# A change to a kernel

A Trainium2 kernel in raw Bass. Each change is traced through the code before it is run; then its result is given, and at the end why.

## The inputs

The reference program's inputs, by name, type and shape:

~~~text
L0_attn_x: float32 [2, 2048, 256]
L0_attn_qkv_w: float32 [256, 768]
L0_attn_qkv_b: float32 [768]
L0_attn_w1_write: float32 [256, 64]
L0_attn_w2_write: float32 [256, 64]
L0_attn_w1_read: float32 [256, 64]
L0_attn_w2_read: float32 [256, 64]
L0_attn_geo_w: float32 [256, 256]
L0_attn_geo_b: float32 [256]
L0_attn_gate_w: float32 [256, 16]
L0_attn_gate_b: float32 [16]
L0_attn_inc_scale: float32 [16]
L0_attn_out_w: float32 [256, 256]
L0_attn_out_b: float32 [256]
L0_ffn_w_gate: int32 [768, 256]
L0_ffn_w_up: int32 [768, 256]
L0_ffn_w_down: int32 [256, 768]
~~~

## The kernel

This version passes the check below. Parts that the changes do not touch are left out, as marked.

~~~python
import concourse.bass as bass
from concourse import mybir
from contextlib import ExitStack
F32 = mybir.dt.float32
BF16 = mybir.dt.bfloat16
I32 = mybir.dt.int32
ALU = mybir.AluOpType
ACT = mybir.ActivationFunctionType
AX = mybir.AxisListType
P = 128
B, T, D, H = 2, 2048, 256, 16
DH = D // H
HID = 768
NK = D // P
CH = 512
NC = B * T // CH
CPB = T // CH
TT = CH // P
NPART = 3
PAIRS = [(0, 1), (0, 2), (0, 3), (1, 2), (1, 3), (2, 3)]
NCOMP = len(PAIRS)
J_SIGN = [1, -1, 1, 1, -1, 1]
SCALE_Q = float(DH) ** -0.5
SCALE_W = 1.0 / 127.0
EPS = 1e-5
MASKED = -1.0e38
GEO_SAFE = 60.0
GEO, DOT = 0, 1
ORDER = (1, 0)
HG = 4
NG = H // HG
PAIRS_IT = B * NG
ITEMS = 2 * PAIRS_IT
NKB = T // P
NQT = T // CH
Q_PARTS = [0, 0, 1, 1, 0, 2]
K_PARTS = [0, 1, 0, 1, 2, 0]
NROW = DH * len(Q_PARTS)
NROWM = NROW + 2
VW = 32
# ... lines 41 to 48 left out
STEPS = steps()
NSTEP = len(STEPS)
NEX = NSTEP * HG
FIRST_OF = {qt: min(s for s, x in enumerate(STEPS) if x[0] == qt) for qt in range(NQT)}
LAST_OF = {qt: max(s for s, x in enumerate(STEPS) if x[0] == qt) for qt in range(NQT)}
def place(s):
    (_, w0), (_, w1) = STEPS[s][1]
    second = CH if w0 + w1 > CH else w0
# ... lines 57 to 65 left out
MAXT = max_tiles()
NMT = len(MAXT)
NMX = NMT + 1
MT_STEP = NSTEP - 1
# ... lines 70 to 72 left out
    out, u, done = [], 0, 0
# ... lines 74 to 82 left out
_TWO = spread([s for s in range(NSTEP)] + [s for s in range(MT_STEP)] + [-1])
MAX_IN_DOT, MAX_IN_GEO = _TWO[:NSTEP], _TWO[NSTEP:]
MAX_IN_FIRST = spread([s for s in range(MT_STEP)] + [-1])
COUNT = (2, 1)
NO_MAXIMA = [[] for _ in range(NSTEP)]
MAX_BEFORE = sum(len(u) for u in MAX_IN_DOT)
def build(nc, xt, x, w_qk, b_qk, w_v, w_line, b_v, b_gate, inc, out_w, out_b, wg, wu, wd, out):
    ctx = ExitStack()
    with ctx:
        parts = nc.dram_tensor("parts", (2, 2, B, NPART, H * DH, T), BF16).ap()
        values = nc.dram_tensor("values", (ITEMS, P, NKB, HG * VW), F32).ap()
        heads = nc.dram_tensor("heads", (ITEMS, P, NKB, HG * DH), F32).ap()
        def sb(name, shape, dt=F32):
            return ctx.enter_context(nc.sbuf_tensor(name, shape, dt))
        ident = sb("ident", [P, P])
        ident16 = sb("ident16", [P, P], BF16)
        mask_kq = sb("mask_kq", [P, P], BF16)
        mask_qk = sb("mask_qk", [P, P], BF16)
        gate_z = sb("gate_z", [P, NC * TT, H])
        wide = sb("wide", [P, 1], I32)
        project(nc, xt, w_qk, b_qk, w_v, w_line, b_v, b_gate, inc, parts, values,
                ident, ident16, mask_kq, mask_qk, gate_z, wide)
        attend(nc, parts, values, heads, ident, ident16, mask_kq, mask_qk, wide)
        finish(nc, x, heads, gate_z, ident, out_w, out_b, wg, wu, wd, out)
def project(nc, xt, w_qk, b_qk, w_v, w_line, b_v, b_gate, inc, parts, values,
            ident, ident16, mask_kq, mask_qk, gate_z, wide):
    LN_WRITES = 1 + NCOMP
    LINKS = 7
    NR = 8
    LINE = 4 * H * 4
    NLN = TT * 2 * H
    with ExitStack() as ctx:
        def sb(name, shape, dt=F32):
            return ctx.enter_context(nc.sbuf_tensor(name, shape, dt))
        def pb(name, shape):
            return ctx.enter_context(nc.psum_tensor(name, shape, F32))
        def sem(name):
            return ctx.enter_context(nc.semaphore(name))
# ... lines 121 to 149 left out
        w_in = sem("w_in")
# ... lines 151 to 166 left out
        passed = sem("sp_passed1")
# ... lines 168 to 192 left out
            def load_x(c, par):
                q.wait_ge(rows_ready, (c - 2) * NR + 4)
                q.sem_inc(passed, 1)
                q.dma_start(xc[par][:, :, :], xt[c].rearrange("(k p) t -> p k t", p=P)).then_inc(x_in[par], 16)
# ... lines 197 to 431 left out
def attend(nc, parts, values, heads, ident, ident16, mask_kq, mask_qk, wide):
    with ExitStack() as ctx:
        def sb(name, shape, dt=F32):
            return ctx.enter_context(nc.sbuf_tensor(name, shape, dt))
        def pb(name, shape):
            return ctx.enter_context(nc.psum_tensor(name, shape, F32))
        def sem(name):
            return ctx.enter_context(nc.semaphore(name))
# ... lines 440 to 445 left out
        on = [sb(f"on{i}", [P, TT, HG * DH]) for i in range(2)]
# ... lines 447 to 455 left out
        ones_ready = sem("ones_ready")
# ... lines 457 to 468 left out
        passed = sem("sp_passed2")
# ... lines 470 to 528 left out
        def _(g):
            g.memset(negm[:, :], 0.0).then_inc(ones_ready, 1)
            for i in range(2):
                g.wait_ge(ones_ready, i + 1)
                g.memset(mp[i][:, :, :], MASKED).then_inc(ones_ready, 1)
            for i in range(3):
                g.wait_ge(ones_ready, i + 3)
                g.memset(ka[i][NROW:NROWM, :, :], 1.0).then_inc(ones_ready, 1)
        @block.tensor
        def _(pe):
# ... lines 539 to 663 left out
        def _(act):
            def item(it, head):
                for n in range(NEX):
                    s = n // HG
                    _, w = place(s)
                    act.wait_ge(ex_ready, it * NEX + n + 1)
                    if n % HG == 0 and not (head and s < 2):
                        act.wait_ge(pv_step, it * NSTEP + s - 1)
                    act.activation(prob[n % 8][:, 0:w], ex[:, n % 2, 0:w], ACT.Exp).then_inc(ex_done, 1)
            item(0, True)
            with act.Fori(1, ITEMS) as it:
                item(it, False)
# ... lines 676 to 711 left out
            def normalise(it, qt, head):
                v.wait_ge(tr_done, it * NQT + qt + 1)
                if not (head and qt < 2):
                    v.wait_ge(on_st[qt % 2], (it * (NQT // 2) + qt // 2) * 16)
                src = pv[:, qt % 2, :].rearrange("p (n w) -> p n w", w=VW)
                v.reciprocal(rz[:, :].unsqueeze(2), src[:, :, DH:DH + 1]).then_inc(rz_ready, 1)
                v.wait_ge(rz_ready, it * NQT + qt + 1)
                v.tensor_tensor(out=on[qt % 2][:, :, :].rearrange("p s (h d) -> p (s h) d", d=DH),
                                in0=src[:, :, 0:DH], in1=rz[:, :].unsqueeze(2).to_broadcast([P, TT * HG, DH]),
                                op=ALU.mult).then_inc(on_ready, 1)
# ... lines 722 to 750 left out
def finish(nc, x, heads, gate_z, ident, out_w, out_b, wg, wu, wd, out):
    NT = NC * TT
    NM = HID // P
    with ExitStack() as ctx:
        def sb(name, shape, dt=F32):
            return ctx.enter_context(nc.sbuf_tensor(name, shape, dt))
        def pb(name, shape):
            return ctx.enter_context(nc.psum_tensor(name, shape, F32))
        def sem(name):
            return ctx.enter_context(nc.semaphore(name))
        wo = sb("wo", [P, NK, D])
        ob = sb("ob", [P, D])
        wgi = sb("wgi", [P, NK, HID], I32)
        wui = sb("wui", [P, NK, HID], I32)
        wdi = sb("wdi", [P, NM, D], I32)
        wgf = sb("wgf", [P, NK, HID])
        wuf = sb("wuf", [P, NK, HID])
        wdf = sb("wdf", [P, NM, D])
        ez = sb("ez", [P, NT, H])
        gsum = sb("gsum", [P, NT])
        gate = sb("gate", [P, NT])
        omg = sb("omg", [P, NT])
        att = [[sb(f"att{a}_{i}", [P, TT, D]) for i in range(2)] for a in range(2)]
        xin = [sb(f"xin{i}", [P, TT, D]) for i in range(2)]
        mix = [sb(f"mix{i}", [P, TT, D]) for i in range(2)]
        ct = [sb(f"ct{i}", [P, NK, CH]) for i in range(2)]
        res = sb("res", [P, NT, D])
        rch = [sb(f"rch{i}", [P, TT, D]) for i in range(2)]
        stat = sb("stat", [P, TT, 6])
        mvc = sb("mvc", [P, TT, 2])
        mv = sb("mv", [P, NT, 2])
        std = sb("std", [P, NT])
        rstd = sb("rstd", [P, NT])
        sg = [sb(f"sg{i}", [P, CH]) for i in range(2)]
        ht = [sb(f"ht{i}", [P, NM, CH]) for i in range(2)]
        pt = pb("pt", [P, NK, CH])
        pg = [pb(f"pg{i}", [P, 2, CH]) for i in range(2)]
        po = [pb(f"po{i}", [P, CH]) for i in range(2)]
        w_in = sem("w_in3")
        att_in = [sem(f"att_in{i}") for i in range(2)]
        wf_ready = sem("wf_ready")
# ... lines 792 to 796 left out
        mix_ready = sem("mix_ready")
        pt_ready = sem("pt_ready")
        ct_ready = sem("ct_ready")
        po_ready = sem("po_ready")
        res_ready = sem("res_ready")
        kept = sem("kept")
        st_ready = sem("st_ready")
        mvc_ready = sem("mvc_ready")
        mv_ready = sem("mv_ready")
        std_ready = sem("std_ready")
        rstd_ready = sem("rstd_ready")
        y_ready = sem("y_ready")
        pg_ready = sem("pg_ready")
        sg_ready = sem("sg_ready")
        ht_ready = sem("ht_ready")
        o_ready = sem("o_ready")
        o_st = sem("o_st")
        passed = sem("sp_passed3")
        v_passed = sem("v_passed")
        block = ctx.enter_context(nc.Block())
        x_v = x.rearrange("(c t p) n -> c p t n", p=P, t=TT)
        out_v = out.rearrange("(c t p) n -> c p t n", p=P, t=TT)
        heads_v = heads[:, :, :, :].rearrange("(b g a) p k n -> a b g p k n", a=2, b=B)
        @block.sync
        def _(q):
            q.dma_start(wo[:, :, :], out_w.rearrange("(k p) n -> p k n", p=P)).then_inc(w_in, 16)
            q.dma_start(ob[:, :], out_b.partition_broadcast(P)).then_inc(w_in, 16)
            q.dma_start(wgi[:, :, :], wg.rearrange("(k p) n -> p k n", p=P)).then_inc(w_in, 16)
            q.dma_start(wui[:, :, :], wu.rearrange("(k p) n -> p k n", p=P)).then_inc(w_in, 16)
            q.dma_start(wdi[:, :, :], wd.rearrange("(k p) n -> p k n", p=P)).then_inc(w_in, 16)
            def load(c, par):
                for a in range(2):
                    for g in range(NG):
                        q.dma_start(att[a][par][:, :, g * HG * DH:(g + 1) * HG * DH],
                                    heads_v[a, c // CPB, g, :, bass.ds((c % CPB) * TT, TT), :])\
                         .then_inc(att_in[par], 16)
                q.dma_start(xin[par][:, :, :], x_v[c]).then_inc(att_in[par], 16)
            load(0, 0)
            load(1, 1)
            with q.Fori(1, NC // 2) as k:
                for par in range(2):
                    q.wait_ge(res_ready, (2 * k + par - 1) * TT)
                    q.sem_inc(passed, 1)
                    load(2 * k + par, par)
            with q.Fori(0, NC) as c:
                q.wait_ge(o_ready, (c + 1) * TT)
                q.sem_inc(passed, 1)
                q.dma_start(out_v[c], res[:, bass.ds(c * TT, TT), :]).then_inc(o_st, 16)
            q.wait_ge(o_st, NC * 16)
        @block.gpsimd
        def _(g):
            def keep(c, par, base):
                g.wait_ge(res_ready, (base + c + 1) * TT)
                g.tensor_copy(res[:, bass.ds(c * TT, TT), :], rch[par][:, :, :]).then_inc(kept, 1)
            g.wait_ge(w_in, 5 * 16)
            with g.Fori(0, NC // 2) as k:
                for par in range(2):
                    g.wait_ge(att_in[par], (k + 1) * 9 * 16)
# ... lines 855 to 857 left out
                    keep(2 * k + par, par, 0)
            with g.Fori(0, NC // 2) as k:
                for par in range(2):
                    keep(2 * k + par, par, NC)
        @block.tensor
        def _(pe):
            pe.wait_ge(w_in, 5 * 16)
            def transposes(src):
                for k in range(NK):
                    for tt in range(TT):
                        last = pe.transpose(pt[:, k, tt * P:(tt + 1) * P], src(tt, k), ident[:, :])
                last.then_inc(pt_ready, 1)
            def turn_mixed(c, par, head):
                pe.wait_ge(mix_ready, (c + 1) * TT)
                if not head:
                    pe.wait_ge(ct_ready, c)
                transposes(lambda tt, k: mix[par][:, tt, k * P:(k + 1) * P])
            def out_chunk(c, par, head):
                pe.wait_ge(ct_ready, c + 1)
                for tt in range(TT):
                    if not (head and tt < 2):
                        pe.wait_ge(res_ready, c * TT + tt - 1)
                    for k in range(NK):
                        last = pe.matmul(po[tt % 2][:, 0:D], ct[par][:, k, tt * P:(tt + 1) * P], wo[:, k, :],
                                         start=k == 0, stop=k == NK - 1)
                    last.then_inc(po_ready, 1)
            turn_mixed(0, 0, True)
            for c in range(2):
                turn_mixed(c + 1, 1 - c, False)
                out_chunk(c, c, c == 0)
            with pe.Fori(1, NC // 2 - 1) as k:
                for par in range(2):
                    turn_mixed(2 * k + par + 1, 1 - par, False)
                    out_chunk(2 * k + par, par, False)
            turn_mixed(NC - 1, 1, False)
            out_chunk(NC - 2, 0, False)
            out_chunk(NC - 1, 1, False)
            def turn_normed(c, par):
                pe.wait_ge(y_ready, (c + 1) * TT)
                pe.wait_ge(ct_ready, NC + c)
                transposes(lambda tt, k: mix[par][:, tt, k * P:(k + 1) * P])
            def hidden(c, par, head):
                pe.wait_ge(ct_ready, NC + c + 1)
                for m in range(NM):
                    if not (head and m < 2):
                        pe.wait_ge(ht_ready, c * NM + m - 1)
                    for i, w in enumerate((wgf, wuf)):
                        for k in range(NK):
                            last = pe.matmul(pg[m % 2][:, i, :], w[:, k, m * P:(m + 1) * P], ct[par][:, k, :],
                                             start=k == 0, stop=k == NK - 1)
                    last.then_inc(pg_ready, 1)
            def down(c, par):
                pe.wait_ge(ht_ready, (c + 1) * NM)
                for tt in range(TT):
                    pe.wait_ge(res_ready, NT + c * TT + tt - 1)
                    for m in range(NM):
                        last = pe.matmul(po[tt % 2][:, 0:D], ht[par][:, m, tt * P:(tt + 1) * P], wdf[:, m, :],
                                         start=m == 0, stop=m == NM - 1)
                    last.then_inc(po_ready, 1)
            turn_normed(0, 0)
            pe.wait_ge(wf_ready, 3)
            for c in range(2):
                hidden(c, c, c == 0)
                turn_normed(c + 1, 1 - c)
                down(c, c)
            with pe.Fori(1, NC // 2 - 1) as k:
                for par in range(2):
                    hidden(2 * k + par, par, False)
                    turn_normed(2 * k + par + 1, 1 - par)
                    down(2 * k + par, par)
            hidden(NC - 2, 0, False)
            turn_normed(NC - 1, 1)
            down(NC - 2, 0)
            hidden(NC - 1, 1, False)
            down(NC - 1, 1)
        @block.scalar
        def _(act):
            act.activation(ez[:, :, :], gate_z[:, :, :], ACT.Exp, scale=-1.0).then_inc(e_ready, 1)
            def columns(c, par, base, head):
                act.wait_ge(pt_ready, base + c + 1)
                if not head:
                    act.wait_ge(po_ready, (base + c - 1) * TT)
                act.activation(ct[par][:, :, :], pt[:, :, :], ACT.Copy).then_inc(ct_ready, 1)
            columns(0, 0, 0, True)
            columns(1, 1, 0, True)
            with act.Fori(1, NC // 2) as k:
                for par in range(2):
                    columns(2 * k + par, par, 0, False)
            def root(n):
                act.wait_ge(mv_ready, n * (NC + 1))
                act.activation(std[:, :], mv[:, :, 1], ACT.Sqrt).then_inc(std_ready, 1)
            root(1)
            def gates(c, head):
                for m in range(NM):
                    act.wait_ge(pg_ready, c * NM + m + 1)
                    if not (head and m < 2):
                        act.wait_ge(ht_ready, c * NM + m - 1)
                    act.activation(sg[m % 2][:, :], pg[m % 2][:, 0, :], ACT.Silu, scale=SCALE_W)\
                       .then_inc(sg_ready, 1)
            columns(0, 0, NC, False)
            for c in range(2):
                gates(c, c == 0)
                columns(c + 1, 1 - c, NC, False)
            with act.Fori(1, NC // 2 - 1) as k:
                for par in range(2):
                    gates(2 * k + par, False)
                    columns(2 * k + par + 1, 1 - par, NC, False)
            gates(NC - 2, False)
            columns(NC - 1, 1, NC, False)
            gates(NC - 1, False)
            root(2)
        @block.vector
        def _(v):
# ... lines 971 to 980 left out
            def mixed(c, par, head):
                v.wait_ge(att_in[par], (c // 2 + 1) * 9 * 16)
                if not head:
                    v.wait_ge(pt_ready, c - 1)
                for tt in range(TT):
                    n = c * TT + tt
                    v.tensor_scalar(mix[par][:, tt, :], att[DOT][par][:, tt, :], omg[:, bass.ds(n, 1)], None,
                                    ALU.mult).then_inc(mix_tmp, 1)
                v.wait_ge(mix_tmp, (c + 1) * TT)
                for tt in range(TT):
                    n = c * TT + tt
                    v.scalar_tensor_tensor(out=mix[par][:, tt, :], in0=att[GEO][par][:, tt, :],
                                           scalar=gate[:, bass.ds(n, 1)], in1=mix[par][:, tt, :],
                                           op0=ALU.mult, op1=ALU.add).then_inc(mix_ready, 1)
            def residual(c, par, base, head, scale):
                if not head:
                    v.wait_ge(kept, base // TT + c - 1)
                for tt in range(TT):
                    v.wait_ge(po_ready, base + c * TT + tt + 1)
                    if scale is None:
                        if tt == 0:
                            v.wait_ge(xb_ready, c + 1)
                        v.tensor_tensor(out=rch[par][:, tt, :], in0=po[tt % 2][:, 0:D], in1=xin[par][:, tt, :],
                                        op=ALU.add).then_inc(res_ready, 1)
                    else:
                        v.scalar_tensor_tensor(out=rch[par][:, tt, :], in0=po[tt % 2][:, 0:D], scalar=scale,
                                               in1=mix[par][:, tt, :], op0=ALU.mult, op1=ALU.add)\
                         .then_inc(res_ready, 1)
                v.wait_ge(res_ready, base + (c + 1) * TT)
                for tt in range(TT):
                    v.bn_stats(stat[:, tt, :], rch[par][:, tt, :]).then_inc(st_ready, 1)
                v.wait_ge(st_ready, base + (c + 1) * TT)
                v.sem_inc(v_passed, 1)
                for tt in range(TT):
                    last = v.bn_aggr(mvc[:, tt, :], stat[:, tt, :])
                last.then_inc(mvc_ready, 1)
                v.wait_ge(mvc_ready, base // TT + c + 1)
                v.tensor_copy(mv[:, bass.ds(c * TT, TT), :], mvc[:, :, :]).then_inc(mv_ready, 1)
            mixed(0, 0, True)
            mixed(1, 1, True)
            for c in range(2):
                residual(c, c, 0, True, None)
                mixed(c + 2, c, False)
            with v.Fori(1, NC // 2 - 1) as k:
                for par in range(2):
                    residual(2 * k + par, par, 0, False, None)
                    mixed(2 * k + par + 2, par, False)
            for c in (NC - 2, NC - 1):
                residual(c, c % 2, 0, False, None)
            def scales(n):
                v.wait_ge(mv_ready, n * (NC + 1) - 1)
                v.tensor_scalar(mv[:, :, 1], mv[:, :, 1], EPS, None, ALU.add).then_inc(mv_ready, 1)
                v.wait_ge(std_ready, n)
                v.reciprocal(rstd[:, :], std[:, :]).then_inc(rstd_ready, 1)
                v.wait_ge(rstd_ready, n)
            def norm(c, dst, done, base):
                v.wait_ge(kept, base + c + 1)
                for tt in range(TT):
                    n = c * TT + tt
                    v.tensor_scalar(dst(tt, n), res[:, bass.ds(n, 1), :].rearrange("p a n -> p (a n)"),
                                    mv[:, bass.ds(n, 1), 0:1].rearrange("p a n -> p (a n)"),
                                    rstd[:, bass.ds(n, 1)], ALU.subtract, ALU.mult).then_inc(done, 1)
            scales(1)
            v.wait_ge(w_in, 5 * 16)
            for wf, wi in ((wgf, wgi), (wuf, wui), (wdf, wdi)):
                v.tensor_copy(wf[:, :, :], wi[:, :, :]).then_inc(wf_ready, 1)
            def ffn_norm(c, par):
                norm(c, lambda tt, n: mix[par][:, tt, :], y_ready, 0)
            def ffn_chunk(c, par):
                for m in range(NM):
                    v.wait_ge(sg_ready, c * NM + m + 1)
                    v.scalar_tensor_tensor(out=ht[par][:, m, :], in0=pg[m % 2][:, 1, :], scalar=SCALE_W,
                                           in1=sg[m % 2][:, :], op0=ALU.mult, op1=ALU.mult).then_inc(ht_ready, 1)
                residual(c, par, NT, False, SCALE_W)
            ffn_norm(0, 0)
            ffn_norm(1, 1)
            with v.Fori(0, NC // 2 - 1) as k:
                for par in range(2):
                    c = 2 * k + par
                    ffn_chunk(c, par)
                    ffn_norm(c + 2, par)
            for c in (NC - 2, NC - 1):
                ffn_chunk(c, c % 2)
            scales(2)
            with v.Fori(0, NC) as c:
                norm(c, lambda tt, n: res[:, bass.ds(n, 1), :].rearrange("p a n -> p (a n)"), o_ready, NC)
_INPUTS = ("xt", "x", "w_qk", "b_qk", "w_v", "w_line", "b_v", "b_gate", "inc", "out_w", "out_b", "wg", "wu", "wd")
def kernel(**inputs):
# ... lines 1069 to 1089 left out
    for name in _INPUTS:
        arr = np.ascontiguousarray(laid[name])
        arrays[f"in_{name}"] = arr
        args.append(nc.dram_tensor(f"in_{name}", arr.shape, mybir.dt.from_np(arr.dtype), kind="ExternalInput").ap())
    out = nc.dram_tensor("out_0", (B * T, D), F32, kind="ExternalOutput").ap()
# ... lines 1095 to 1098 left out
~~~

## The check

Each version is built for the chip and then run in the instruction-level simulator with its race detector on. The run must end, and the outputs must be finite and agree with the reference within bounds. A version can fail by a data race, a semaphore race, a deadlock, NaN or inf, wrong values, a read of memory that it has not written, or a refusal by the build. The simulator fills memory that was never written with NaN and refuses most reads of bytes that still belong to an earlier tile.

## Change 1, to the kernel above

~~~diff
--- before.py
+++ after.py
@@ -100,10 +100,15 @@
         mask_qk = sb("mask_qk", [P, P], BF16)
         gate_z = sb("gate_z", [P, NC * TT, H])
         wide = sb("wide", [P, 1], I32)
+        weights = {
+            "int": sb("w_int", [P, NK * HID], I32), "gate": sb("wg_f", [P, NK, HID]),
+            "up": sb("wu_f", [P, NK, HID]), "down": sb("wd_f", [P, HID // P, D]),
+            "out": sb("wo", [P, NK, D]), "out_b": sb("ob", [P, D])}
         project(nc, xt, w_qk, b_qk, w_v, w_line, b_v, b_gate, inc, parts, values,
                 ident, ident16, mask_kq, mask_qk, gate_z, wide)
-        attend(nc, parts, values, heads, ident, ident16, mask_kq, mask_qk, wide)
-        finish(nc, x, heads, gate_z, ident, out_w, out_b, wg, wu, wd, out)
+        attend(nc, parts, values, heads, ident, ident16, mask_kq, mask_qk, wide,
+               out_w, out_b, wg, wu, wd, weights)
+        finish(nc, x, heads, gate_z, ident, weights, out)
 def project(nc, xt, w_qk, b_qk, w_v, w_line, b_v, b_gate, inc, parts, values,
             ident, ident16, mask_kq, mask_qk, gate_z, wide):
     LN_WRITES = 1 + NCOMP
@@ -429,7 +434,7 @@
                 chunk(c, False, False)
             for m in range(NR):
                 first_rest(NC - 1, m, False)
-def attend(nc, parts, values, heads, ident, ident16, mask_kq, mask_qk, wide):
+def attend(nc, parts, values, heads, ident, ident16, mask_kq, mask_qk, wide, out_w, out_b, wg, wu, wd, weights):
     with ExitStack() as ctx:
         def sb(name, shape, dt=F32):
             return ctx.enter_context(nc.sbuf_tensor(name, shape, dt))
@@ -466,6 +471,8 @@
         mx_free = [sem(f"mx_free{i}") for i in range(2)]
         negm_ready = [sem(f"negm_ready{i}") for i in range(2)]
         mrow_ready = sem("mrow_ready")
+        w_load = sem("w_load")
+        w_conv = sem("w_conv")
         passed = sem("sp_passed2")
         block = ctx.enter_context(nc.Block())
         @block.sync
@@ -534,6 +541,18 @@
             for i in range(3):
                 g.wait_ge(ones_ready, i + 3)
                 g.memset(ka[i][NROW:NROWM, :, :], 1.0).then_inc(ones_ready, 1)
+            g.dma_start(weights["out"][:, :, :], out_w.rearrange("(k p) n -> p k n", p=P)).then_inc(w_load, 16)
+            g.dma_start(weights["out_b"][:, :], out_b.partition_broadcast(P)).then_inc(w_load, 16)
+            g.wait_ge(w_load, 32)
+            for i, (name, src) in enumerate((("gate", wg), ("up", wu), ("down", wd))):
+                n = src.shape[0] // P
+                raw = weights["int"][:, :].rearrange("p (k n) -> p k n", k=n)
+                if i:
+                    g.wait_ge(w_conv, i)
+                g.dma_start(raw, src.rearrange("(k p) n -> p k n", p=P)).then_inc(w_load, 16)
+                g.wait_ge(w_load, (i + 3) * 16)
+                g.tensor_copy(weights[name][:, :, :], raw).then_inc(w_conv, 1)
+            g.wait_ge(w_conv, 3)
         @block.tensor
         def _(pe):
             pe.wait_ge(ones_ready, 6)
@@ -748,9 +767,10 @@
             pair(PAIRS_IT - 1, False, True)
             take(ITEMS - 1, NQT - 1, False)
             normalise(ITEMS - 1, NQT - 1, False)
-def finish(nc, x, heads, gate_z, ident, out_w, out_b, wg, wu, wd, out):
+def finish(nc, x, heads, gate_z, ident, weights, out):
     NT = NC * TT
     NM = HID // P
+    FIRST, SECOND = 0, 1
     with ExitStack() as ctx:
         def sb(name, shape, dt=F32):
             return ctx.enter_context(nc.sbuf_tensor(name, shape, dt))
@@ -758,59 +778,53 @@
             return ctx.enter_context(nc.psum_tensor(name, shape, F32))
         def sem(name):
             return ctx.enter_context(nc.semaphore(name))
-        wo = sb("wo", [P, NK, D])
-        ob = sb("ob", [P, D])
-        wgi = sb("wgi", [P, NK, HID], I32)
-        wui = sb("wui", [P, NK, HID], I32)
-        wdi = sb("wdi", [P, NM, D], I32)
-        wgf = sb("wgf", [P, NK, HID])
-        wuf = sb("wuf", [P, NK, HID])
-        wdf = sb("wdf", [P, NM, D])
+        wo, ob, wgf, wuf, wdf = (weights[n] for n in ("out", "out_b", "gate", "up", "down"))
         ez = sb("ez", [P, NT, H])
         gsum = sb("gsum", [P, NT])
         gate = sb("gate", [P, NT])
         omg = sb("omg", [P, NT])
         att = [[sb(f"att{a}_{i}", [P, TT, D]) for i in range(2)] for a in range(2)]
         xin = [sb(f"xin{i}", [P, TT, D]) for i in range(2)]
-        mix = [sb(f"mix{i}", [P, TT, D]) for i in range(2)]
-        ct = [sb(f"ct{i}", [P, NK, CH]) for i in range(2)]
-        res = sb("res", [P, NT, D])
-        rch = [sb(f"rch{i}", [P, TT, D]) for i in range(2)]
-        stat = sb("stat", [P, TT, 6])
-        mvc = sb("mvc", [P, TT, 2])
-        mv = sb("mv", [P, NT, 2])
-        std = sb("std", [P, NT])
-        rstd = sb("rstd", [P, NT])
+        mix = sb("mix", [P, TT, D])
+        mix_t = sb("mix_t", [P, NK, CH])
+        y = [sb(f"y{i}", [P, TT, D]) for i in range(2)]
+        y_t = sb("y_t", [P, NK, CH])
+        sums = [sb(f"sums{i}", [P, TT, D]) for i in range(2)]
+        stat = sb("stat", [P, 2, TT, 6])
+        mean_var = sb("mean_var", [P, 2, TT, 2])
+        var_eps = sb("var_eps", [P, 2, TT])
+        std = sb("std", [P, 2, TT])
+        rstd = sb("rstd", [P, 2, TT])
         sg = [sb(f"sg{i}", [P, CH]) for i in range(2)]
-        ht = [sb(f"ht{i}", [P, NM, CH]) for i in range(2)]
+        ht = sb("ht", [P, NM, CH])
+        res = [sb(f"res{i}", [P, TT, D]) for i in range(2)]
         pt = pb("pt", [P, NK, CH])
         pg = [pb(f"pg{i}", [P, 2, CH]) for i in range(2)]
         po = [pb(f"po{i}", [P, CH]) for i in range(2)]
-        w_in = sem("w_in3")
         att_in = [sem(f"att_in{i}") for i in range(2)]
-        wf_ready = sem("wf_ready")
+        xin_in = [sem(f"xin_in{i}") for i in range(2)]
         e_ready = sem("e_ready")
         dve = sem("dve3")
         gate_ready = sem("gate_ready")
         xb_ready = sem("xb_ready")
         mix_tmp = sem("mix_tmp")
         mix_ready = sem("mix_ready")
-        pt_ready = sem("pt_ready")
-        ct_ready = sem("ct_ready")
-        po_ready = sem("po_ready")
-        res_ready = sem("res_ready")
-        kept = sem("kept")
-        st_ready = sem("st_ready")
-        mvc_ready = sem("mvc_ready")
-        mv_ready = sem("mv_ready")
+        mix_turned = sem("mix_turned")
+        mix_t_ready = sem("mix_t_ready")
+        y_turned = sem("y_turned")
+        y_t_ready = sem("y_t_ready")
+        prod_ready = [sem(f"prod_ready{i}") for i in range(2)]
+        sums_ready = [sem(f"sums_ready{i}") for i in range(2)]
+        stat_ready = [sem(f"stat_ready{i}") for i in range(2)]
+        mv_ready = [sem(f"mv_ready{i}") for i in range(2)]
+        var_ready = [sem(f"var_ready{i}") for i in range(2)]
         std_ready = sem("std_ready")
         rstd_ready = sem("rstd_ready")
-        y_ready = sem("y_ready")
+        normed = [sem(f"normed{i}") for i in range(2)]
         pg_ready = sem("pg_ready")
         sg_ready = sem("sg_ready")
         ht_ready = sem("ht_ready")
-        o_ready = sem("o_ready")
-        o_st = sem("o_st")
+        res_st = [sem(f"res_st{i}") for i in range(2)]
         passed = sem("sp_passed3")
         v_passed = sem("v_passed")
         block = ctx.enter_context(nc.Block())
@@ -819,153 +833,174 @@
         heads_v = heads[:, :, :, :].rearrange("(b g a) p k n -> a b g p k n", a=2, b=B)
         @block.sync
         def _(q):
-            q.dma_start(wo[:, :, :], out_w.rearrange("(k p) n -> p k n", p=P)).then_inc(w_in, 16)
-            q.dma_start(ob[:, :], out_b.partition_broadcast(P)).then_inc(w_in, 16)
-            q.dma_start(wgi[:, :, :], wg.rearrange("(k p) n -> p k n", p=P)).then_inc(w_in, 16)
-            q.dma_start(wui[:, :, :], wu.rearrange("(k p) n -> p k n", p=P)).then_inc(w_in, 16)
-            q.dma_start(wdi[:, :, :], wd.rearrange("(k p) n -> p k n", p=P)).then_inc(w_in, 16)
-            def load(c, par):
+            def load_att(c, par):
                 for a in range(2):
                     for g in range(NG):
                         q.dma_start(att[a][par][:, :, g * HG * DH:(g + 1) * HG * DH],
                                     heads_v[a, c // CPB, g, :, bass.ds((c % CPB) * TT, TT), :])\
                          .then_inc(att_in[par], 16)
-                q.dma_start(xin[par][:, :, :], x_v[c]).then_inc(att_in[par], 16)
-            load(0, 0)
-            load(1, 1)
-            with q.Fori(1, NC // 2) as k:
-                for par in range(2):
-                    q.wait_ge(res_ready, (2 * k + par - 1) * TT)
+            def load_x(c, par):
+                q.dma_start(xin[par][:, :, :], x_v[c]).then_inc(xin_in[par], 16)
+            def round_(c, par, more_x, more_att, has_second):
+                if more_x:
+                    q.wait_ge(sums_ready[FIRST], (c + 2) * TT)
                     q.sem_inc(passed, 1)
-                    load(2 * k + par, par)
-            with q.Fori(0, NC) as c:
-                q.wait_ge(o_ready, (c + 1) * TT)
-                q.sem_inc(passed, 1)
-                q.dma_start(out_v[c], res[:, bass.ds(c * TT, TT), :]).then_inc(o_st, 16)
-            q.wait_ge(o_st, NC * 16)
+                    load_x(c + 3, 1 - par)
+                if more_att:
+                    q.wait_ge(mix_ready, (c + 3) * TT)
+                    q.sem_inc(passed, 1)
+                    load_att(c + 4, par)
+                if has_second:
+                    q.wait_ge(normed[SECOND], c * TT)
+                    q.sem_inc(passed, 1)
+                    q.dma_start(out_v[c - 1], res[1 - par][:, :, :]).then_inc(res_st[1 - par], 16)
+            load_att(0, 0)
+            load_x(0, 0)
+            load_att(1, 1)
+            load_x(1, 1)
+            for c in range(2):
+                q.wait_ge(mix_ready, (c + 1) * TT)
+                load_att(c + 2, c)
+            q.wait_ge(sums_ready[FIRST], TT)
+            load_x(2, 0)
+            round_(0, 0, True, True, False)
+            with q.Fori(0, NC // 2 - 3) as k:
+                round_(2 * k + 1, 1, True, True, True)
+                round_(2 * k + 2, 0, True, True, True)
+            for c in range(NC - 5, NC):
+                round_(c, c % 2, c + 3 < NC, c + 4 < NC, True)
+            q.wait_ge(normed[SECOND], NC * TT)
+            q.dma_start(out_v[NC - 1], res[1][:, :, :]).then_inc(res_st[1], 16)
+            for i in range(2):
+                q.wait_ge(res_st[i], NC // 2 * 16)
         @block.gpsimd
         def _(g):
-            def keep(c, par, base):
-                g.wait_ge(res_ready, (base + c + 1) * TT)
-                g.tensor_copy(res[:, bass.ds(c * TT, TT), :], rch[par][:, :, :]).then_inc(kept, 1)
-            g.wait_ge(w_in, 5 * 16)
             with g.Fori(0, NC // 2) as k:
                 for par in range(2):
-                    g.wait_ge(att_in[par], (k + 1) * 9 * 16)
+                    g.wait_ge(xin_in[par], (k + 1) * 16)
                     g.tensor_tensor(out=xin[par][:, :, :], in0=xin[par][:, :, :],
                                     in1=ob[:, :].unsqueeze(1).to_broadcast([P, TT, D]), op=ALU.add)\
                      .then_inc(xb_ready, 1)
-                    keep(2 * k + par, par, 0)
-            with g.Fori(0, NC // 2) as k:
-                for par in range(2):
-                    keep(2 * k + par, par, NC)
         @block.tensor
         def _(pe):
-            pe.wait_ge(w_in, 5 * 16)
             def transposes(src):
                 for k in range(NK):
                     for tt in range(TT):
-                        last = pe.transpose(pt[:, k, tt * P:(tt + 1) * P], src(tt, k), ident[:, :])
-                last.then_inc(pt_ready, 1)
-            def turn_mixed(c, par, head):
+                        last = pe.transpose(pt[:, k, tt * P:(tt + 1) * P], src[:, tt, k * P:(k + 1) * P],
+                                            ident[:, :])
+                return last
+            def turn_mixed(c, head):
                 pe.wait_ge(mix_ready, (c + 1) * TT)
                 if not head:
-                    pe.wait_ge(ct_ready, c)
-                transposes(lambda tt, k: mix[par][:, tt, k * P:(k + 1) * P])
-            def out_chunk(c, par, head):
-                pe.wait_ge(ct_ready, c + 1)
+                    pe.wait_ge(mix_t_ready, c)
+                    if not isinstance(c, int) or c > 1:
+                        pe.wait_ge(y_t_ready, c)
+                transposes(mix).then_inc(mix_turned, 1)
+            def turn_normed(c, par, mixed_before):
+                pe.wait_ge(normed[FIRST], (c + 1) * TT)
+                pe.wait_ge(mix_t_ready, mixed_before)
+                transposes(y[par]).then_inc(y_turned, 1)
+            def out_chunk(c, head, second):
+                pe.wait_ge(mix_t_ready, c + 1)
                 for tt in range(TT):
-                    if not (head and tt < 2):
-                        pe.wait_ge(res_ready, c * TT + tt - 1)
+                    if tt >= 2:
+                        pe.wait_ge(sums_ready[FIRST], c * TT + tt - 1)
+                    elif second:
+                        pe.wait_ge(sums_ready[FIRST], c * TT)
+                    elif not head:
+                        pe.wait_ge(sums_ready[SECOND], (c - 2) * TT + tt + 3)
                     for k in range(NK):
-                        last = pe.matmul(po[tt % 2][:, 0:D], ct[par][:, k, tt * P:(tt + 1) * P], wo[:, k, :],
+                        last = pe.matmul(po[tt % 2][:, 0:D], mix_t[:, k, tt * P:(tt + 1) * P], wo[:, k, :],
                                          start=k == 0, stop=k == NK - 1)
-                    last.then_inc(po_ready, 1)
-            turn_mixed(0, 0, True)
-            for c in range(2):
-                turn_mixed(c + 1, 1 - c, False)
-                out_chunk(c, c, c == 0)
-            with pe.Fori(1, NC // 2 - 1) as k:
-                for par in range(2):
-                    turn_mixed(2 * k + par + 1, 1 - par, False)
-                    out_chunk(2 * k + par, par, False)
-            turn_mixed(NC - 1, 1, False)
-            out_chunk(NC - 2, 0, False)
-            out_chunk(NC - 1, 1, False)
-            def turn_normed(c, par):
-                pe.wait_ge(y_ready, (c + 1) * TT)
-                pe.wait_ge(ct_ready, NC + c)
-                transposes(lambda tt, k: mix[par][:, tt, k * P:(k + 1) * P])
-            def hidden(c, par, head):
-                pe.wait_ge(ct_ready, NC + c + 1)
+                    last.then_inc(prod_ready[FIRST], 1)
+            def hidden(c, head):
+                pe.wait_ge(y_t_ready, c + 1)
                 for m in range(NM):
                     if not (head and m < 2):
                         pe.wait_ge(ht_ready, c * NM + m - 1)
                     for i, w in enumerate((wgf, wuf)):
                         for k in range(NK):
-                            last = pe.matmul(pg[m % 2][:, i, :], w[:, k, m * P:(m + 1) * P], ct[par][:, k, :],
+                            last = pe.matmul(pg[m % 2][:, i, :], w[:, k, m * P:(m + 1) * P], y_t[:, k, :],
                                              start=k == 0, stop=k == NK - 1)
                     last.then_inc(pg_ready, 1)
-            def down(c, par):
-                pe.wait_ge(ht_ready, (c + 1) * NM)
-                for tt in range(TT):
-                    pe.wait_ge(res_ready, NT + c * TT + tt - 1)
+            def down(c, tts, has_first):
+                if 0 in tts:
+                    pe.wait_ge(ht_ready, (c + 1) * NM)
+                for tt in tts:
+                    if tt >= 2:
+                        pe.wait_ge(sums_ready[SECOND], c * TT + tt - 1)
+                    elif has_first:
+                        pe.wait_ge(sums_ready[FIRST], (c + 1) * TT + tt + 3)
+                    else:
+                        pe.wait_ge(sums_ready[SECOND], (c - 1) * TT + tt + 3)
                     for m in range(NM):
-                        last = pe.matmul(po[tt % 2][:, 0:D], ht[par][:, m, tt * P:(tt + 1) * P], wdf[:, m, :],
+                        last = pe.matmul(po[tt % 2][:, 0:D], ht[:, m, tt * P:(tt + 1) * P], wdf[:, m, :],
                                          start=m == 0, stop=m == NM - 1)
-                    last.then_inc(po_ready, 1)
-            turn_normed(0, 0)
-            pe.wait_ge(wf_ready, 3)
-            for c in range(2):
-                hidden(c, c, c == 0)
-                turn_normed(c + 1, 1 - c)
-                down(c, c)
-            with pe.Fori(1, NC // 2 - 1) as k:
-                for par in range(2):
-                    hidden(2 * k + par, par, False)
-                    turn_normed(2 * k + par + 1, 1 - par)
-                    down(2 * k + par, par)
-            hidden(NC - 2, 0, False)
-            turn_normed(NC - 1, 1)
-            down(NC - 2, 0)
-            hidden(NC - 1, 1, False)
-            down(NC - 1, 1)
+                    last.then_inc(prod_ready[SECOND], 1)
+            def round_(c, par, head, has_first, has_mix):
+                if has_first:
+                    out_chunk(c + 1, False, head)
+                hidden(c, head)
+                if has_first:
+                    turn_normed(c + 1, 1 - par, c + 2)
+                down(c, (0, 1), has_first)
+                if has_mix:
+                    turn_mixed(c + 2, False)
+                down(c, (2, 3), has_first)
+            turn_mixed(0, True)
+            out_chunk(0, True, False)
+            turn_mixed(1, False)
+            turn_normed(0, 0, 2)
+            round_(0, 0, True, True, True)
+            with pe.Fori(0, NC // 2 - 2) as k:
+                round_(2 * k + 1, 1, False, True, True)
+                round_(2 * k + 2, 0, False, True, True)
+            round_(NC - 3, 1, False, True, True)
+            round_(NC - 2, 0, False, True, False)
+            round_(NC - 1, 1, False, False, False)
         @block.scalar
         def _(act):
             act.activation(ez[:, :, :], gate_z[:, :, :], ACT.Exp, scale=-1.0).then_inc(e_ready, 1)
-            def columns(c, par, base, head):
-                act.wait_ge(pt_ready, base + c + 1)
+            def mixed_columns(c, head):
+                act.wait_ge(mix_turned, c + 1)
                 if not head:
-                    act.wait_ge(po_ready, (base + c - 1) * TT)
-                act.activation(ct[par][:, :, :], pt[:, :, :], ACT.Copy).then_inc(ct_ready, 1)
-            columns(0, 0, 0, True)
-            columns(1, 1, 0, True)
-            with act.Fori(1, NC // 2) as k:
-                for par in range(2):
-                    columns(2 * k + par, par, 0, False)
-            def root(n):
-                act.wait_ge(mv_ready, n * (NC + 1))
-                act.activation(std[:, :], mv[:, :, 1], ACT.Sqrt).then_inc(std_ready, 1)
-            root(1)
-            def gates(c, head):
+                    act.wait_ge(prod_ready[FIRST], c * TT)
+                act.activation(mix_t[:, :, :], pt[:, :, :], ACT.Copy).then_inc(mix_t_ready, 1)
+            def normed_columns(c, head):
+                act.wait_ge(y_turned, c + 1)
+                if not head:
+                    act.wait_ge(pg_ready, c * NM)
+                act.activation(y_t[:, :, :], pt[:, :, :], ACT.Copy).then_inc(y_t_ready, 1)
+            def roots(first, second):
+                lo, hi = (0 if first is not None else 1), (2 if second is not None else 1)
+                if first is not None:
+                    act.wait_ge(var_ready[FIRST], first)
+                if second is not None:
+                    act.wait_ge(var_ready[SECOND], second)
+                act.activation(std[:, lo:hi, :], var_eps[:, lo:hi, :], ACT.Sqrt).then_inc(std_ready, 1)
+            def round_(c, head, has_first, has_mix):
                 for m in range(NM):
                     act.wait_ge(pg_ready, c * NM + m + 1)
                     if not (head and m < 2):
                         act.wait_ge(ht_ready, c * NM + m - 1)
                     act.activation(sg[m % 2][:, :], pg[m % 2][:, 0, :], ACT.Silu, scale=SCALE_W)\
                        .then_inc(sg_ready, 1)
-            columns(0, 0, NC, False)
-            for c in range(2):
-                gates(c, c == 0)
-                columns(c + 1, 1 - c, NC, False)
-            with act.Fori(1, NC // 2 - 1) as k:
-                for par in range(2):
-                    gates(2 * k + par, False)
-                    columns(2 * k + par + 1, 1 - par, NC, False)
-            gates(NC - 2, False)
-            columns(NC - 1, 1, NC, False)
-            gates(NC - 1, False)
-            root(2)
+                    if m == 1:
+                        roots(c + 2 if has_first else None, None if head else c)
+                if has_first:
+                    normed_columns(c + 1, False)
+                if has_mix:
+                    mixed_columns(c + 2, False)
+            mixed_columns(0, True)
+            mixed_columns(1, False)
+            roots(1, None)
+            normed_columns(0, True)
+            round_(0, True, True, True)
+            with act.Fori(1, NC - 2) as c:
+                round_(c, False, True, True)
+            round_(NC - 2, False, True, False)
+            round_(NC - 1, False, False, False)
+            roots(None, NC)
         @block.vector
         def _(v):
             v.wait_ge(e_ready, 1)
@@ -979,91 +1014,90 @@
             v.tensor_scalar(omg[:, :], gsum[:, :], -1.0 / H, 1.0, ALU.mult, ALU.add).then_inc(gate_ready, 1)
             v.wait_ge(gate_ready, 2)
             def mixed(c, par, head):
-                v.wait_ge(att_in[par], (c // 2 + 1) * 9 * 16)
+                v.wait_ge(att_in[par], (c // 2 + 1) * 8 * 16)
                 if not head:
-                    v.wait_ge(pt_ready, c - 1)
+                    v.wait_ge(mix_turned, c)
                 for tt in range(TT):
                     n = c * TT + tt
-                    v.tensor_scalar(mix[par][:, tt, :], att[DOT][par][:, tt, :], omg[:, bass.ds(n, 1)], None,
+                    v.tensor_scalar(mix[:, tt, :], att[DOT][par][:, tt, :], omg[:, bass.ds(n, 1)], None,
                                     ALU.mult).then_inc(mix_tmp, 1)
                 v.wait_ge(mix_tmp, (c + 1) * TT)
                 for tt in range(TT):
                     n = c * TT + tt
-                    v.scalar_tensor_tensor(out=mix[par][:, tt, :], in0=att[GEO][par][:, tt, :],
-                                           scalar=gate[:, bass.ds(n, 1)], in1=mix[par][:, tt, :],
+                    v.scalar_tensor_tensor(out=mix[:, tt, :], in0=att[GEO][par][:, tt, :],
+                                           scalar=gate[:, bass.ds(n, 1)], in1=mix[:, tt, :],
                                            op0=ALU.mult, op1=ALU.add).then_inc(mix_ready, 1)
-            def residual(c, par, base, head, scale):
+            def add_up(c, par, norm, head):
                 if not head:
-                    v.wait_ge(kept, base // TT + c - 1)
+                    v.wait_ge(normed[norm], c * TT)
                 for tt in range(TT):
-                    v.wait_ge(po_ready, base + c * TT + tt + 1)
-                    if scale is None:
+                    v.wait_ge(prod_ready[norm], c * TT + tt + 1)
+                    if norm == FIRST:
                         if tt == 0:
                             v.wait_ge(xb_ready, c + 1)
-                        v.tensor_tensor(out=rch[par][:, tt, :], in0=po[tt % 2][:, 0:D], in1=xin[par][:, tt, :],
-                                        op=ALU.add).then_inc(res_ready, 1)
+                        v.tensor_tensor(out=sums[norm][:, tt, :], in0=po[tt % 2][:, 0:D], in1=xin[par][:, tt, :],
+                                        op=ALU.add).then_inc(sums_ready[norm], 1)
                     else:
-                        v.scalar_tensor_tensor(out=rch[par][:, tt, :], in0=po[tt % 2][:, 0:D], scalar=scale,
-                                               in1=mix[par][:, tt, :], op0=ALU.mult, op1=ALU.add)\
-                         .then_inc(res_ready, 1)
-                v.wait_ge(res_ready, base + (c + 1) * TT)
+                        v.scalar_tensor_tensor(out=sums[norm][:, tt, :], in0=po[tt % 2][:, 0:D], scalar=SCALE_W,
+                                               in1=y[par][:, tt, :], op0=ALU.mult, op1=ALU.add)\
+                         .then_inc(sums_ready[norm], 1)
+                v.wait_ge(sums_ready[norm], (c + 1) * TT)
                 for tt in range(TT):
-                    v.bn_stats(stat[:, tt, :], rch[par][:, tt, :]).then_inc(st_ready, 1)
-                v.wait_ge(st_ready, base + (c + 1) * TT)
+                    v.bn_stats(stat[:, norm, tt, :], sums[norm][:, tt, :]).then_inc(stat_ready[norm], 1)
+                v.wait_ge(stat_ready[norm], (c + 1) * TT)
                 v.sem_inc(v_passed, 1)
                 for tt in range(TT):
-                    last = v.bn_aggr(mvc[:, tt, :], stat[:, tt, :])
-                last.then_inc(mvc_ready, 1)
-                v.wait_ge(mvc_ready, base // TT + c + 1)
-                v.tensor_copy(mv[:, bass.ds(c * TT, TT), :], mvc[:, :, :]).then_inc(mv_ready, 1)
-            mixed(0, 0, True)
-            mixed(1, 1, True)
-            for c in range(2):
-                residual(c, c, 0, True, None)
-                mixed(c + 2, c, False)
-            with v.Fori(1, NC // 2 - 1) as k:
-                for par in range(2):
-                    residual(2 * k + par, par, 0, False, None)
-                    mixed(2 * k + par + 2, par, False)
-            for c in (NC - 2, NC - 1):
-                residual(c, c % 2, 0, False, None)
-            def scales(n):
-                v.wait_ge(mv_ready, n * (NC + 1) - 1)
-                v.tensor_scalar(mv[:, :, 1], mv[:, :, 1], EPS, None, ALU.add).then_inc(mv_ready, 1)
+                    last = v.bn_aggr(mean_var[:, norm, tt, :], stat[:, norm, tt, :])
+                last.then_inc(mv_ready[norm], 1)
+                v.wait_ge(mv_ready[norm], c + 1)
+                v.tensor_scalar(var_eps[:, norm, :], mean_var[:, norm, :, 1], EPS, None, ALU.add)\
+                 .then_inc(var_ready[norm], 1)
+            def scales(n, lo, hi):
                 v.wait_ge(std_ready, n)
-                v.reciprocal(rstd[:, :], std[:, :]).then_inc(rstd_ready, 1)
+                v.reciprocal(rstd[:, lo:hi, :], std[:, lo:hi, :]).then_inc(rstd_ready, 1)
                 v.wait_ge(rstd_ready, n)
-            def norm(c, dst, done, base):
-                v.wait_ge(kept, base + c + 1)
+            def normalise(c, par, norm, head):
+                if not head:
+                    if norm == FIRST:
+                        v.wait_ge(y_turned, c - 1)
+                    else:
+                        v.wait_ge(res_st[par], (c // 2) * 16)
                 for tt in range(TT):
-                    n = c * TT + tt
-                    v.tensor_scalar(dst(tt, n), res[:, bass.ds(n, 1), :].rearrange("p a n -> p (a n)"),
-                                    mv[:, bass.ds(n, 1), 0:1].rearrange("p a n -> p (a n)"),
-                                    rstd[:, bass.ds(n, 1)], ALU.subtract, ALU.mult).then_inc(done, 1)
-            scales(1)
-            v.wait_ge(w_in, 5 * 16)
-            for wf, wi in ((wgf, wgi), (wuf, wui), (wdf, wdi)):
-                v.tensor_copy(wf[:, :, :], wi[:, :, :]).then_inc(wf_ready, 1)
-            def ffn_norm(c, par):
-                norm(c, lambda tt, n: mix[par][:, tt, :], y_ready, 0)
-            def ffn_chunk(c, par):
+                    v.tensor_scalar((y, res)[norm][par][:, tt, :], sums[norm][:, tt, :],
+                                    mean_var[:, norm, tt, 0:1], rstd[:, norm, tt:tt + 1],
+                                    ALU.subtract, ALU.mult).then_inc(normed[norm], 1)
+            def round_(c, par, has_first, has_mix, has_second, second_head):
+                if has_first:
+                    add_up(c + 1, 1 - par, FIRST, False)
                 for m in range(NM):
                     v.wait_ge(sg_ready, c * NM + m + 1)
-                    v.scalar_tensor_tensor(out=ht[par][:, m, :], in0=pg[m % 2][:, 1, :], scalar=SCALE_W,
+                    v.scalar_tensor_tensor(out=ht[:, m, :], in0=pg[m % 2][:, 1, :], scalar=SCALE_W,
                                            in1=sg[m % 2][:, :], op0=ALU.mult, op1=ALU.mult).then_inc(ht_ready, 1)
-                residual(c, par, NT, False, SCALE_W)
-            ffn_norm(0, 0)
-            ffn_norm(1, 1)
-            with v.Fori(0, NC // 2 - 1) as k:
-                for par in range(2):
-                    c = 2 * k + par
-                    ffn_chunk(c, par)
-                    ffn_norm(c + 2, par)
-            for c in (NC - 2, NC - 1):
-                ffn_chunk(c, c % 2)
-            scales(2)
-            with v.Fori(0, NC) as c:
-                norm(c, lambda tt, n: res[:, bass.ds(n, 1), :].rearrange("p a n -> p (a n)"), o_ready, NC)
+                    if m == 1:
+                        scales(c + 2, 0 if has_first else 1, 2 if has_second else 1)
+                        if has_first:
+                            normalise(c + 1, 1 - par, FIRST, isinstance(c, int) and c == 0)
+                    if m == 2 and has_mix:
+                        mixed(c + 2, par, False)
+                    if m == 3 and has_second:
+                        normalise(c - 1, 1 - par, SECOND, second_head)
+                add_up(c, par, SECOND, not has_second)
+            mixed(0, 0, True)
+            mixed(1, 1, False)
+            add_up(0, 0, FIRST, True)
+            scales(1, 0, 1)
+            normalise(0, 0, FIRST, True)
+            round_(0, 0, True, True, False, True)
+            for c in (1, 2):
+                round_(c, c % 2, True, True, True, True)
+            with v.Fori(1, NC // 2 - 2) as k:
+                round_(2 * k + 1, 1, True, True, True, False)
+                round_(2 * k + 2, 0, True, True, True, False)
+            round_(NC - 3, 1, True, True, True, False)
+            round_(NC - 2, 0, True, False, True, False)
+            round_(NC - 1, 1, False, False, True, False)
+            scales(NC + 2, 1, 2)
+            normalise(NC - 1, 1, SECOND, False)
 _INPUTS = ("xt", "x", "w_qk", "b_qk", "w_v", "w_line", "b_v", "b_gate", "inc", "out_w", "out_b", "wg", "wu", "wd")
 def kernel(**inputs):
     import numpy as np
~~~

### Trace

1. Hunks in order.
- `build`: new persistent SBUF `w_int` (I32 [P,1536]), `wg_f`, `wu_f`, `wd_f`, `wo`, `ob`.
- `attend`: new semaphores `w_load`, `w_conv`; GpSimd loads and converts the weights.
- `finish` buffers: single `mix`, `mix_t`, `y_t`, `ht`; paired `y`, `res`; `sums`, `stat`, `mean_var`, `var_eps`, `std`, `rstd` indexed by norm. PSUM `pt`, `pg`, `po` unchanged. Counters split per stream.
- sync: `load_att`, `load_x`, `round_`, stores on `res_st`.
- gpsimd: waits on `xin_in`; `keep` removed.
- tensor, scalar, vector: both passes interleaved in `round_`. NC=8, TT=4, NM=6.

2. Weights in `attend`. Two DMAs, then `wait_ge(w_load, 32)`, which needs both in full. Each later DMA is alone in flight, waited at 48, 64, 80. `w_int` is rewritten behind `wait_ge(w_conv, i)`. Shapes: 2×768 = 6×256 = 1536. Persistent growth is 4×6 KiB + 2 + 1 = 27 KiB per partition; the allocations of `project` and `attend` are left out, so the total cannot be formed. `finish` drops its `w_in` and `wf_ready` waits; `g.wait_ge(w_conv, 3)` ends the GpSimd stream after all writes, and the block boundary carries them, as it carries `heads`.

3. Sync counts. `Fori(0, 1)` gives rounds 1, 2; then 3..7. x loads: 0, 1, 2, then c+3 for c=0..4. att loads: 0..3, then c+4 for c=0..3. Stores c−1 for c=1..7, plus chunk 7: four per parity, 64 each. `load_x(c+3)` waits `sums_ready[FIRST] >= (c+2)*4`: chunk c+1, same parity, fully read. `load_att(c+4)` waits `mix_ready >= (c+3)*4`; the `mix_tmp` reads precede through `wait_ge(mix_tmp, ...)`. `att_in` counts 8 DMAs per chunk, matching `8 * 16`, and the next batch on a parity is issued only after the previous one was consumed.

4. Does the prologue progress? Vector `mixed(0)`; PE `turn_mixed(0)`; ACT `mixed_columns(0)`; PE `out_chunk(0)` tt 0, 1, while tt 2 waits `sums_ready[FIRST] >= 1`. Vector `mixed(1)` needs `mix_turned >= 1` and att chunk 1, then `add_up(0)` supplies sums 1..4. PE `turn_mixed(1)` waits mix_ready 8, mix_t_ready 1. ACT `mixed_columns(1)` waits `prod_ready[FIRST] >= 4`. `roots(1, None)`, `scales(1,0,1)`, `normalise(0)`, `turn_normed(0,0,2)`, `normed_columns(0)` follow in a chain. No cycle.

5. Round 0. `out_chunk(1)` tt 0, 1 wait FIRST sums 4; tt 2, 3 wait 5, 6, from `add_up(1)`. `hidden(0)` m=2 waits `ht_ready >= 1`. ACT: Silu m=0, m=1, then `roots(2, None)`, `var_ready[FIRST]` = 2. Vector m=1, `scales(2,0,1)`, `normalise(1)`. At m=2 `mixed(2)` waits `mix_turned >= 2`, met, and att chunk 2. `turn_normed(1, 1, 2)`; `down(0)` tt 0, 1 wait FIRST sums 7, 8. `turn_mixed(2)` waits `y_t_ready >= 2`, given by `normed_columns(1)` after `y_turned` 2 and `pg_ready` 6. `down` tt 2, 3 wait SECOND sums 1, 2. All met.

6. Middle and last rounds. Round 1: `out_chunk(2)` waits SECOND sums 3, 4, from `add_up(0, SECOND)`. `roots(3, 1)`; `std_ready` becomes 3, and `scales(3,0,2)` matches. `normalise(0, SECOND)` at m=3 makes `normed[SECOND]` 4, which `add_up(1, SECOND)` waits for. Round 3: `normalise(2, SECOND)` waits `res_st[0] >= 16`; sync round 1 issues that store after FIRST sums 12 and `mix_ready` 16, both reached in vector round 1. Round 5: `normalise(4)` needs store 2, issued in sync round 3 after sums 20 and mix_ready 24+4 = (3+3)*4 is 24, so 24, reached in vector round 3. Round 7: `down(7)` tt 0, 1 wait (6*4+3)=27, 28, from `add_up(6, SECOND)`. `roots(None, 7)` gives std 9, `roots(None, 8)` gives 10 = NC+2. Round lists cover 0..7 on all three engines. No deadlock appears.

7. Is `pt` overwritten under an ACT copy? Order on PE: mixed(1), normed(0), normed(1), mixed(2), normed(2), mixed(3). `turn_normed(0)` waits `mix_t_ready >= 2`. `turn_normed(1, 1, 2)` follows `normed_columns(0)`, which `hidden(0)` waited for by `y_t_ready >= 1`. `turn_mixed(c+2)` waits `y_t_ready >= c+2`, the copy of normed c+1. `turn_normed(c+1)` waits `mix_t_ready >= c+2`, the copy of mixed c+1, the last writer before. Covered throughout.

8. Single `ht`. `down(c)` reads all of it; vector rewrites `ht[:, 0]` in round c+1 after `add_up(c, SECOND)` waited `prod_ready[SECOND] >= 4c+4`. `mix_t` and `y_t` rewrites wait `prod_ready[FIRST] >= c*4` and `pg_ready >= c*6`. `mix` rewrites wait `mix_turned >= c`, which PE reached after `mix_ready`.

9. `y[par]`: is it rewritten under a reader? `normalise(c+1, FIRST)` in round c writes `y[1-par]`, last read by PE (`y_turned >= c`, waited) and by vector `add_up(c-1, SECOND)`, which then waited on its own `sums_ready[SECOND]`. Closed.

10. Statistics. `sums[norm]` rewrite waits `normed[norm] >= c*4`, which also covers the `mean_var` and `rstd` scalar reads for `bn_aggr`. `rstd` rewrite in `scales(c+2)`: the FIRST reader `normalise(c)` was waited in `add_up(c+1)`; the SECOND reader `normalise(c-2)` in `add_up(c-1, SECOND)`. In round 7 the FIRST half is not written. Final `scales(10,1,2)` follows `add_up(7)`'s wait on `normed[SECOND] >= 28`. `stat` rewrite follows `mv_ready`. `mean_var` rewrite against the `var_eps` op reading it: that op's completion reaches vector through `var_ready`, `roots`, `std_ready`.

11. `var_eps` rewrite against `roots`. FIRST: written in `add_up(c+1)`; previous reader is the root of round c−1, waited by `scales(c+1)`. SECOND: written at the end of round c; previous reader the root of round c, waited by `scales(c+2)`. Round 0 reads only `0:1`; `var_eps[:,1]` is first read in round 1 after `var_ready[SECOND] >= 1`. No unwritten read.

12. `std` rewrite against the reciprocal. Root of round c follows `pg_ready >= 6c+2` and `ht_ready >= 6c`, later than `scales(c+1)` with its `rstd_ready` wait. Round 0: `var_ready[FIRST] >= 2` follows `scales(1)`. Final `roots(None, 8)` waits `var_ready[SECOND] >= 8`, after `scales(9)`.

13. Semaphore ambiguity. Each new counter has one incrementing engine. `res_st[par]`: a store is issued only after `normed[SECOND]`, which waited for the earlier store, except chunks 0→2, where the wait of 16 applies in round 3. `xb_ready` increments in chunk order; chunk c+1's add needs `xin_in`, issued in time (step 3). GpSimd's in-place add on `xin` follows the DMA, which follows the vector read.

14. Build. `finish` uses about 37 semaphores of the 256 on the core, of which some are reserved. `c > 1` is evaluated only for ints; inside `Fori`, `c + 2 if has_first` is plain. Values: `SCALE_W`, `EPS`, parities of `xin`, `y`, `res` match chunk parity.

15. Weighing. No race, cycle or wrong index was found. Riskiest: `pt` shared by two transposed streams, closed by `wait_ge(y_t_ready, c)` and `wait_ge(mix_t_ready, mixed_before)`. Remaining risks are the 27 KiB added under `project` and `attend`, and register use by the many dynamic waits in `Fori`. The forecast is a pass.

Verdict before the run: it passes the check (chance of passing: 62 in 100).

### Result

The version failed with a data race.

~~~text
RaceCondition: Serialization hazard (Pool instruction with Q7 core 0 writing SBUF partitions 96-111 then Pool instruction with Q7 core 6 writing SBUF partitions 96-111): the earlier instruction is Pool instruction #96 and engine Pool is only synchronized with Pool instructions through #95 when the current instruction issues; two Q7 cores both reading, or both writing, the same 16 SBUF partitions at the same time can corrupt data and hang the Pool engine (seen on trn2 hardware). Make the Pool engine wait for the earlier instruction's completion before it issues the current one.
Earlier instruction:
I-2295 :  PL Memset wait:S[ones_ready]>=5 out=[dt.bfloat16@ka2_set+786432:[[8192, 2], [1, 8192]]] mode=Const constant=16256  update:S[ones_ready]++1
Current instruction:
I-2301 :  PL TensorCopy wait:S[w_load]>=48 out=[dt.float32@wg_f_set:[[1536, 128], [1, 1536]]] in=[dt.int32@w_int_set:[[1536, 128], [1, 1536]]]  update:S[w_conv]++1
~~~

## Trying a fix

The message pairs the last GpSimd memset in `attend`, on `ka2_set`, with the first `g.tensor_copy` into `wg_f_set`. `NROW` is 16*6 = 96, so the memset's operand starts at partition 96 and Q7 core 0 serves 96-111; the copy starts at partition 0, so core 6 serves them. The memset waits for `ones_ready` 5 and raises it to 6. The added code then waits only on `w_load`, which says nothing of that memset: hence synchronized through #95 but not #96. The added `g.tensor_copy(weights[name]...)` line set it off. A repair can make Pool wait for `ones_ready` 6 before the copy. One wait after the memset loop, ahead of the weight DMAs, covers all three copies. The other added Pool computes, in `finish`, start at partition 0 throughout, so keep one core mapping.

~~~diff
--- before.py
+++ after.py
@@ -542,4 +542,5 @@
                 g.wait_ge(ones_ready, i + 3)
                 g.memset(ka[i][NROW:NROWM, :, :], 1.0).then_inc(ones_ready, 1)
+            g.wait_ge(ones_ready, 6)
             g.dma_start(weights["out"][:, :, :], out_w.rearrange("(k p) n -> p k n", p=P)).then_inc(w_load, 16)
             g.dma_start(weights["out_b"][:, :], out_b.partition_broadcast(P)).then_inc(w_load, 16)
~~~

The six memsets raise `ones_ready` by one each, so 6 is reached exactly when the last is complete, and the tensor engine already waits for the same count. Pool then knows of #96 before any copy. No buffer or cycle is added, since the memsets need nothing from the weight loads. The remaining risk is a second fault in the rebuilt `finish`, whose interleaved counters this run never reached; the trace's counts there hold on recounting. Chance of passing: 79 in 100.

The patched version passed the check.

The run confirms that Pool must wait for the sixth memset before its weight copies; the patched version was not run on a chip. The patch cures the fault, and gives up starting the two `out` and `out_b` DMAs before that memset completes; a wait just before the first copy would also do. The cause's "The other added Pool computes, in `finish`" is false: the `g.tensor_tensor` there was already in the kernel, and only its wait changed.

## Why change 1 failed

A Pool compute instruction's cores are counted from its operand's start partition, as the message shows: core 0 serves partitions 96-111 in the memset and core 6 serves them in the copy. Consecutive Pool instructions are no barrier between cores, by the Trainium skill's GPSIMD Engine Reference. So two of them may meet on the same 16 partitions even when the tensors differ. Before the change each memset after the first waited for the one before, and the last had no Pool successor in that block. The chip was not run.

The trace in hindsight. Step 2 went wrong. It opened with "Two DMAs, then `wait_ge(w_load, 32)`" and checked the new GpSimd lines only against each other. It never looked at the memsets directly above them on the same engine. The printed code showed the gap: the memsets are chained although they write different tensors, and in the printed lines the sixth increment is awaited only by `pe.wait_ge(ones_ready, 6)`, on another engine. Step 15's "No race" followed from that omission.

Step 14 says "about 37" semaphores; `finish` declares 35. Step 6's "24+4" is a slip; the wait is 24. Step 13's "except chunks 0→2" is no exception: chunk 2's store follows a `normalise` that waited for chunk 0's store, as with the later chunks. The trace named no second fault, and the patched version's pass showed none.

To carry over. A wait on a DMA in between gives that order only if the DMA was itself issued after a wait or an explicit drain that covers the earlier instruction.
